# A change to a kernel

A Trainium2 kernel in raw Bass. Each change is traced through the code before it is run; then its result is given, and at the end why.

## The inputs

From the reference program:

~~~python
kernel_name = 'mk_prb_d2_jaxref_r8_d3ea71'
~~~

The reference program's inputs, by name, type and shape:

~~~text
L0_attn_x: float32 [8, 512, 128]
L0_attn_Wqkv: float32 [384, 128]
L0_attn_bqkv: float32 [384]
L0_attn_Wout: float32 [128, 128]
L0_attn_bout: float32 [128]
L0_attn_gamma: float32 [128]
L0_attn_beta: float32 [128]
L0_ffn_gate_w: float32 [8, 128]
L0_ffn_gate_up_w: float32 [8, 1024, 128]
L0_ffn_down_w: float32 [8, 128, 512]
L1_attn_Wz: float32 [2, 128, 128]
L1_attn_bz: float32 [2, 128]
L1_attn_Wh: float32 [2, 128, 128]
L1_attn_bh: float32 [2, 128]
L1_ffn_Wp: float32 [128, 128]
L1_ffn_sim_matrix: float32 [8, 128]
L1_ffn_temperature: float32 []
L1_ffn_W1: float32 [8, 128, 512]
L1_ffn_b1: float32 [8, 512]
L1_ffn_W2: float32 [8, 512, 128]
L1_ffn_b2: float32 [8, 128]
~~~

## The kernel

This version passes the check below. Parts that the changes do not touch are left out, as marked.

~~~python
import concourse.bass as bass
from concourse import mybir
from concourse.alu_op_type import AluOpType as ALU
from contextlib import ExitStack
P = 128
B, S, D = 8, 512, 128
NT = B * S // P
TPS = S // P
HT, HG = NT // 2, B // 2
H, HE = 16, 8
HV = HE + 1
QW = 2 * D + H * HV
E, F = 8, 512
FC = F // P
NBLK = 2 * NT + E - 1
NB = 2 * HT + E - 1
NS = 4
N0 = 2 * NB
ROW = D
FEAT_EPS = 1e-4
LN_EPS = 1e-5
NORM_EPS = 1e-12
LOADS = 4
TPL = NT // LOADS
NXG, NXT, NYB, NHT = 8, 3, 4, 3
NWS, W_AHEAD, T_AHEAD = 6, 4, 7
NEX = 8
LAG = 14
NX = NB + 12
BIG = 3.0e38
PIECE = 8
CHUNKS = 2 * HT // PIECE
DUMMY = 2 * NT * P
ROOT_SEED = float(0x5f3759df)
BEHIND = (1, 1, 2, 2)
RESULTS_AT = (None, 2, 3, 3)
RESULTS_ADD_AT = (5, 6, 8, 9)
STORE_AT = (13, 14, 15, 16)
# ... lines 39 to 57 stand in the diff
M_BANK, T_BANK, S_BANK = 3, 4, 7
class Chain:
    def __init__(self, engine, sem):
        self.engine, self.sem, self.n = engine, sem, 0
    def add(self, ins):
        ins.then_inc(self.sem, 1)
        self.n += 1
    def wait(self):
        self.engine.wait_ge(self.sem, self.n)
    def link(self, ins):
        self.add(ins)
        self.wait()
def after(engine, sem, n):
    if n > 0:
        engine.wait_ge(sem, n)
def uses(n, slots, slot):
    return len(range(slot, n, slots))
def build(nc, x_d, wqkv_d, bqkv_d, wout_d, bout_d, gamma_d, beta_d, gatew_d, gu_d, dw_d,
          wz_d, bz_d, wh_d, bh_d, wp_d, sim_d, temp_d, w1_d, b1_d, w2_d, b2_d, list0_d, list1_d, res_d, out_d):
    fp32, bf16 = mybir.dt.float32, mybir.dt.bfloat16
    i32, u32 = mybir.dt.int32, mybir.dt.uint32
    ACT = mybir.ActivationFunctionType
    AX = mybir.AxisListType
    ctx = ExitStack()
    with ctx:
# ... lines 83 to 88 left out
        x = sb("x", [P, NT * D])
        xn = sb("xn", [P, NT * ROW])
        xnT = sb("xnT", [P, NT * P])
# ... lines 92 to 94 left out
        big = sb("big", [P, NT * QW])
# ... lines 96 to 129 left out
        sim = sb("sim", [E, D])
        simn = sb("simn", [E, 4])
        simT = sb("simT", [P, E])
        st = sb("st", [P, NT * 6])
        sto = st
        ln = sb("ln", [P, 8 * NT])
        lg = sb("lg", [P, HT * E])
        rs = [sb(f"rs{k}", [P, HT]) for k in range(8)]
        r9 = sb("r9", [P, E + 1])
        r8 = [sb(f"r8_{k}", [P, E]) for k in range(5)]
        r8i = [sb(f"r8i_{k}", [P, E], i32) for k in range(2)]
# ... lines 141 to 143 left out
        dsti = [sb(f"dsti{k}", [P, 2 * HT], i32) for k in range(2)]
        base, low, away = (sb(f"dst_{k}", [P, 2 * HT]) for k in ("base", "low", "away"))
        rows = [sb(f"rows{k}", [P, NB], i32) for k in range(2)]
        tokens = [sb(f"tokens{k}", [P, NB], i32) for k in range(2)]
        slot_wgt = [sb(f"slot_wgt{k}", [P, NB]) for k in range(2)]
        bexf = sb("bexf", [1, NB])
        bex = [sb(f"bex{s}", [1, NB], i32) for s in range(NS)]
# ... lines 151 to 162 left out
        rank = scr[:, 7680:7936]
# ... lines 164 to 180 left out
        def result(r, p):
            return yr[r % HG][p] if r < HG * (NS - 1) else y_tail[r % HG][p]
# ... lines 183 to 189 left out
        xs_in = sems("xs_in", NS)
# ... lines 191 to 193 left out
        var_ready, sqrt_ready, rstd_ready = sem("var_ready"), sem("sqrt_ready"), sem("rstd_ready")
        o_rstd = sem("o_rstd")
# ... lines 196 to 229 left out
        SMALL = [(wqkv, wqkv_d), (wout, wout_d), (gatew, gatew_d), (wz, wz_d), (wh, wh_d), (wps[:, 0:D], wp_d),
                 (bzh[:, 0:2], bz_d), (bzh[:, 2:4], bh_d), (sim, sim_d),
# ... lines 232 to 236 left out
        res_rows = res_d[0:2 * NT * P, :].rearrange("(t p) d -> p t d", p=P)
# ... lines 238 to 269 left out
        def xn_wait(engine, l, g):
            if l == 0:
                engine.wait_ge(xn_pool, 2 * (g + 1))
                engine.wait_ge(xn_act, 2 * (g + 1))
            else:
                engine.wait_ge(xn_dve, (TPS - 1) * (g + 1))
                engine.wait_ge(xn_act, HT + g + 1)
# ... lines 277 to 286 left out
        def gru_slot(k):
            a, i = divmod(k, B)
            return GRU_FROM[a] + 2 * i
        def gru_units(slot, behind):
            return [k for k in range(2 * B) if gru_slot(k) + behind == slot]
        def gru_outs(slot, behind):
            return [g for g in range(B) if GRU_FROM[g // HG] + GRU_OUT_AFTER[g % HG] + behind == slot]
        @block.sync
        def _(sp):
            for k in range(LOADS):
                sp.dma_start(group(x, k, TPL), x_rows[:, k * TPL:(k + 1) * TPL, :]).then_inc(x_in[k], 16)
            def store_tokens(l, g):
                xn_wait(sp, l, g)
# ... lines 300 to 319 left out
            def stage_stored(s):
                for slot in range(NYB):
                    sp.wait_ge(y_out[slot], 16 * uses((s + 1) * NB, NYB, slot))
            def load_results(s, k):
# ... lines 324 to 327 left out
                if r == 0:
                    attention_read(NT - 8)
                if 1 <= s < NS - 1:
                    sp.wait_ge(list_psum, s + 2)
                if r < HG * (NS - 1):
                    after(sp, y_added, r - HG + 1)
                for p in range(2):
                    sp.dma_start(group(result(r, p), 0), res_rows[:, p * NT + g * TPS:p * NT + (g + 1) * TPS, :])\
                        .then_inc(y_in[k] if s < NS - 1 else y_last[k], 16)
# ... lines 337 to 349 left out
            for s in range(NS):
# ... lines 351 to 353 left out
                for b in range(NB):
                    if b + W_AHEAD < NB:
                        load_weights(s, b + W_AHEAD)
                    if s in (1, 2):
                        for k in range(HG):
                            if b == AT[s]["store"][k]:
# ... lines 360 to 363 left out
                    if s == 1 and 12 <= b < 12 + E:
                        e = b - 12
                        if e == 0:
                            attention_read(NT)
                            load_bias()
                        sp.dma_start(w2[:, e * F:(e + 1) * F], w2_d[:, e * F:(e + 1) * F]).then_inc(w2_in, 16)
                    if s == NS - 1 and b in STORE_AT:
                        store_out(STORE_AT.index(b))
            sp.wait_ge(gate_psum, NS * NB)
            for k in range(HG):
                load_results(NS - 1, k)
# ... lines 375 to 378 left out
        def _(pool):
# ... lines 380 to 382 left out
            c.wait()
            def select(t, pattern, base, mult, op, value):
                c.add(pool.affine_select(out=t, in_=t, compare_op=op, fill=value, base=base, pattern=pattern,
# ... lines 386 to 391 left out
            c.wait()
            select(blocks, [[HE, H], [0, HV]], HE - 1, -1, ALU.is_ge, 0.0)
            for to, pattern, first, mult in ((lane, [[1, P]], 0, 0), (block_at, [[P, NB]], 0, 0), (dummy_row, [[P, NB]], DUMMY, 1),
                                             (token_row, [[NT * P, 2], [P, HT]], -DUMMY, 1)):
                c.add(pool.iota(to[:], pattern, base=first, channel_multiplier=mult, allow_small_or_imprecise_dtypes=True))
            c.add(pool.iota(rev[:], [[-1, E]], base=E, channel_multiplier=0, allow_small_or_imprecise_dtypes=True))
            c.wait()
            pool.memset(r9[:, 0:1], 0.0).then_inc(consts_ready, 1)
            def normalise(k):
                pool.wait_ge(rstd_ready, k + 1)
                for t in range(k * TPL, (k + 1) * TPL, 2):
                    pool.tensor_scalar(xn[:, t * ROW:t * ROW + D], x[:, t * D:(t + 1) * D], ln[:, t:t + 1],
                                       ln[:, NT + t:NT + t + 1], ALU.subtract, ALU.mult).then_inc(xn_pool, 1)
            normalise(0)
            normalise(1)
            values = big[:].rearrange("p (t c) -> p t c", c=QW)[:, :, 2 * D:QW].rearrange("p t (h c) -> p t h c", c=HV)
            pool.memset(values[:, :, :, HE], 1.0).then_inc(ones_ready, 1)
            def fetch(n):
                s, b = divmod(n, NB)
                if b == 0:
                    pool.wait_ge(list_read, s + 1)
                    pool.wait_ge(xs_in[s], 16 * HG)
                after(pool, xgT_psum, n - NXG + 1)
                pool.indirect_dma_start(xg[n % NXG], None, stores[s % 2],
                                        bass.IndirectOffsetOnAxis(ap=tokens[s % 2][:, b:b + 1].bitcast(u32), axis=0))\
                    .then_inc(xg_in[n % NXG], 16)
            def put_result(n):
                pool.wait_ge(y_ready, n + 1)
                pool.indirect_dma_start(res_d, bass.IndirectOffsetOnAxis(ap=rows[n // NB % 2][:, n % NB:n % NB + 1].bitcast(u32), axis=0),
                                        yb[n % NYB], None).then_inc(y_out[n % NYB], 16)
            normalise(2)
            normalise(3)
            for n in range(T_AHEAD):
                fetch(n)
            for s in range(NS):
# ... lines 427 to 434 stand in the diff
                    if s == 1 and b == 9:
                        pool.wait_ge(prod_ready, NT)
                        pool.wait_ge(state_psum, B * (TPS - 1))
                        pool.wait_ge(qT_psum, B)
                        pool.memset(b2r, 0.0).then_inc(b2r_zero, 1)
                    if b >= 1:
                        put_result(n - 1)
        @block.tensor
        def _(pe):
            mm, xpose = nc.tensor.matmul, nc.tensor.transpose
            pe.wait_ge(consts_ready, 1)
            pe.wait_ge(small_in, NSMALL)
            def cols(j, n=P):
                return slice(j * n, (j + 1) * n)
            def to_channels(l, g):
                n = l * B + g
                xn_wait(pe, l, g)
                after(pe, xT_ready, n - 1)
                at = 4 * l + g % 2
                for j in range(TPS):
                    t = g * TPS + j
# ... lines 456 to 482 left out
            def ranks(s):
# ... lines 484 to 547 left out
            def attention_step(b):
# ... lines 549 to 551 left out
                if b == 0:
                    bias_wait(pe, NT // 2 - 1)
# ... lines 554 to 561 left out
                if b < NT:
                    running(b)
                    update(b)
            def routers():
                pe.wait_ge(simn_ready, 1)
                pe.wait_ge(prod_ready, NT)
                xpose(bank[4][:, 0:E], sim[:], ident[0:E, 0:E])
# ... lines 569 to 581 left out
            def boundary(s, b):
# ... lines 583 to 587 left out
                for k in range(HG):
                    if at["xT"][k] == b:
# ... lines 590 to 595 left out
                for k in range(HG):
                    if at["proj"][k] == b:
                        to_router(g0 + k)
                route_side(s, b)
            def route_side(s, b):
                if AT[s]["ranks"] == b:
                    ranks(s + 1)
                for k in range(CHUNKS):
                    if AT[s]["chunks"][k] == b:
# ... lines 605 to 645 left out
            def ffn(s):
# ... lines 647 to 651 left out
                for b in range(NB + behind):
# ... lines 653 to 661 left out
                    if s < 2 and b < NB:
                        attention_step(n - LAG)
                    if s == 0:
                        if b + QKV_FROM < NT // 2:
# ... lines 666 to 700 left out
            def recurrence(slot):
                for k in gru_units(slot, 0):
                    gru(k)
                for a in range(2):
                    if slot == GRU_FROM[a] + 8:
                        xpose_comb(a)
                for g in gru_outs(slot, 0):
# ... lines 708 to 711 left out
            ranks(0)
# ... lines 713 to 725 left out
        def _(act):
# ... lines 727 to 731 left out
            def root(l, k):
                act.wait_ge(var_ready, l * LOADS + k + 1)
                ts = slice(k * TPL, (k + 1) * TPL)
                fn(ln[:, 4 * NT:5 * NT][:, ts], ln[:, 3 * NT:4 * NT][:, ts], ACT.Sqrt).then_inc(sqrt_ready, 1)
            def normalise(l, t):
                act.wait_ge(rstd_ready, LOADS + t // HT + 1 if l else t // TPL + 1)
                fn(xn[:, t * ROW:t * ROW + D], x[:, t * D:(t + 1) * D], ACT.Identity, bias=ln[:, 2 * NT + t:2 * NT + t + 1],
                   scale=ln[:, NT + t:NT + t + 1]).then_inc(xn_act, 1)
# ... lines 740 to 758 left out
            def gap(s):
                act.wait_ge(gap_ready, s + 1)
                fn(rs[5][:], rs[4][:], ACT.Tanh, scale=0.5).then_inc(gap_tanh, 1)
            root(0, 0)
            for k in range(2):
                for t in range(k * TPL + 1, (k + 1) * TPL, 2):
                    normalise(0, t)
                if k == 0:
                    root(0, 1)
            evict_xT(0, 0)
            evict_xT(0, 1)
            root(0, 2)
            root(0, 3)
# ... lines 772 to 774 left out
            for t in range(HT + 1, NT, 2):
# ... lines 776 to 778 left out
            gap(0)
# ... lines 780 to 799 left out
            def o_norm(t):
                act.wait_ge(o_rstd, t // HT + 1)
                o = attn_o[:, t * D:(t + 1) * D]
                fn(o, o, ACT.Identity, bias=ln[:, 2 * NT + t:2 * NT + t + 1], scale=ln[:, NT + t:NT + t + 1])\
# ... lines 804 to 839 left out
            def boundary_evictions(s, b):
                at, a = AT[s], s - 1
                for k in range(HG):
                    if b == at["xT_evict"][k]:
                        evict_xT(1, a * HG + k)
                for k in range(HG):
                    if b == at["proj_evict"][k]:
                        evict_router(a * HG + k)
            def boundary(s, b):
                at, a = AT[s], s - 1
                for k in range(HG):
                    if b == at["theirs"][k]:
                        normalise(1, a * HT + k * TPS + TPS - 1)
                if b == at["gap"]:
                    gap(s + 1)
# ... lines 855 to 872 left out
            def ffn(s):
# ... lines 874 to 877 left out
                for b in range(NB + behind):
                    n = first + b
                    if s < 2 and b < NB:
                        attention_step(n - LAG - 1)
# ... lines 882 to 893 left out
                    if b < NB:
# ... lines 895 to 898 left out
                        for a in range(2):
                            if n == GRU_FROM[a] + 9:
                                evict_combT(a)
                    if s == 0:
                        for u in EXP_AT.get(b, ()):
                            exponentials(u)
                        if b == AT[0]["gap"]:
                            gap(1)
                    for t in range(NT):
                        a = t // HT
                        if s < 2 and b < NB and n == O_NORM_AT[a] + t % HT // O_NORM_TILES[a]:
                            o_norm(t)
                    if s in (1, 2):
                        boundary(s, b)
            for s in range(NS):
                ffn(s)
        @block.vector
        def _(dve):
            v = nc.vector
            c = Chain(dve, dve_step)
            def variances(stats, k0, k1):
                st6 = stats[:, k0 * 6:k1 * 6].rearrange("p (t k) -> p t k", k=6)
# ... lines 921 to 931 stand in the diff
                c.link(v.tensor_tensor(out=t, in0=t, in1=value, op=ALU.mult))
                c.link(v.tensor_scalar(t, t, -0.5, 1.5, ALU.mult, ALU.add))
# ... lines 934 to 968 stand in the diff
                    ts = range(k * TPL, (k + 1) * TPL, 2)
                else:
                    dve.wait_ge(rstd_ready, LOADS + k // HG + 1)
                    ts = range(k * TPS, (k + 1) * TPS - 1)
                for t in ts:
                    v.tensor_scalar(xn[:, t * ROW:t * ROW + D], x[:, t * D:(t + 1) * D], ln[:, t:t + 1],
                                    ln[:, NT + t:NT + t + 1], ALU.subtract, ALU.mult).then_inc(xn_dve, 1)
            def per_tile(a):
                return a[:].unsqueeze(2).to_broadcast([P, HT, E])
            def picks(s):
                eq_, cand, oh1, L2, oh2, scan, dest = rt
                revb = rev[:].unsqueeze(1).to_broadcast([P, HT, E])
                for scores, best, oh, r in ((lg[:], rs[0], oh1, rs[1]), (L2, rs[2], oh2, rs[3])):
                    yield v.tensor_reduce(out=best[:], in_=three(scores), axis=AX.X, op=ALU.max)
                    yield v.tensor_tensor(out=three(eq_), in0=three(scores), in1=per_tile(best), op=ALU.is_equal)
                    yield v.tensor_tensor(out=three(cand), in0=three(eq_), in1=revb, op=ALU.mult)
                    yield v.tensor_reduce(out=r[:], in_=three(cand), axis=AX.X, op=ALU.max)
                    yield v.tensor_tensor(out=three(oh), in0=three(cand), in1=per_tile(r), op=ALU.is_equal)
                    if oh is oh1:
                        yield v.scalar_tensor_tensor(out=L2, in0=oh1, scalar=-BIG, in1=lg[:], op0=ALU.mult, op1=ALU.add)
                v.tensor_tensor(out=m16[:].rearrange("p (e t) -> p t e", e=E), in0=three(oh1), in1=three(oh2),
                                op=ALU.add).then_inc(picks_ready, 1)
                v.tensor_tensor(out=rs[4][:], in0=rs[2][:], in1=rs[0][:], op=ALU.subtract).then_inc(gap_ready, 1)
            def places(s):
# ... lines 993 to 995 left out
                v.tensor_copy(rank, at[:, 0:2 * HT * E]).then_inc(ranks_read, 1)
                dve.wait_ge(ranks_read, s + 1)
                before, tot = rank[:, 0:HT * E], rank[:, HT * E:2 * HT * E]
                yield v.tensor_tensor_scan(out=scan, data0=ones[:], data1=tot, initial=0.0, op0=ALU.mult, op1=ALU.add)
                ends = scan.rearrange("p (e t) -> p e t", e=E)
                yield v.tensor_copy(r9[:, 1:E + 1], ends[:, :, HT - 1])
                yield v.tensor_tensor(out=r8[0][:], in0=r9[:, 1:E + 1], in1=r9[:, 0:E], op=ALU.subtract)
                yield v.tensor_scalar(r8i[0][:], r8[0][:], float(P - 1), None, ALU.add)
                sh = P.bit_length() - 1
                yield v.tensor_scalar(r8i[1][:], r8i[0][:], sh, sh, ALU.logical_shift_right, ALU.logical_shift_left)
                yield v.tensor_copy(r8[1][:], r8i[1][:])
                yield v.tensor_tensor_scan(out=r8[2][:], data0=ones[:, 0:E], data1=r8[1][:], initial=0.0,
                                           op0=ALU.mult, op1=ALU.add)
                yield v.tensor_tensor(out=r8[3][:], in0=r8[2][:], in1=r8[1][:], op=ALU.subtract)
                yield v.tensor_tensor(out=r8[4][:], in0=r8[3][:], in1=r9[:, 0:E], op=ALU.subtract)
                yield v.tensor_tensor(out=scan, in0=scan, in1=tot, op=ALU.subtract)
                yield v.tensor_tensor(out=scan, in0=scan, in1=before, op=ALU.add)
                yield v.tensor_tensor(out=dest.rearrange("p (e t) -> p e t", e=E), in0=ends,
# ... lines 1014 to 1016 left out
                c.add(v.tensor_scalar(w0, rs[5][:], -0.5, 0.5, ALU.mult, ALU.add))
                c.add(v.tensor_scalar(w1, rs[5][:], 0.5, 0.5, ALU.mult, ALU.add))
                for k, oh in enumerate((oh1, oh2)):
                    yield v.tensor_tensor(out=three(cand), in0=three(oh),
                                          in1=dest.rearrange("p (e t) -> p t e", e=E), op=ALU.mult)
                    yield v.tensor_reduce(out=dst[:, k * HT:(k + 1) * HT], in_=three(cand), axis=AX.X, op=ALU.add)
            def experts(s):
                eq_, cand, oh1, L2, oh2, scan, dest = rt
                w0, w1 = wgt[s % 2][:, 0:HT], wgt[s % 2][:, HT:2 * HT]
                yield v.tensor_tensor(out=three(cmpb), in0=block_at[0:1, :].unsqueeze(2).to_broadcast([1, NB, E]),
                                      in1=r8[2][0:1, :].unsqueeze(1).to_broadcast([1, NB, E]), op=ALU.is_ge)
                yield v.tensor_reduce(out=bexf[:], in_=three(cmpb), axis=AX.X, op=ALU.add)
                v.tensor_scalar(bex[s][:], bexf[:], float(E - 1), None, ALU.min).then_inc(blocks_ready, 1)
                if s >= 2:
                    after(dve, combT_psum, s - 2)
                    yield v.tensor_tensor(out=three(eq_), in0=three(oh1), in1=w0.unsqueeze(2).to_broadcast([P, HT, E]),
                                          op=ALU.mult)
                    yield v.tensor_tensor(out=three(cand), in0=three(oh2), in1=w1.unsqueeze(2).to_broadcast([P, HT, E]),
                                          op=ALU.mult)
                    c.wait()
                    v.tensor_tensor(out=comb, in0=eq_, in1=cand, op=ALU.add).then_inc(comb_ready, 1)
            def build_list(s):
# ... lines 1039 to 1044 left out
                if s >= 2:
                    dve.wait_ge(y_added, (s - 1) * HG)
                    dve.wait_ge(prod_ready, NT)
                yield v.tensor_copy(dsti[0][:], dst[:])
                yield v.tensor_scalar(dsti[1][:], dsti[0][:], sh, sh, ALU.logical_shift_right, ALU.logical_shift_left)
                yield v.tensor_copy(base[:], dsti[1][:])
                yield v.tensor_tensor(out=low[:], in0=dst[:], in1=base[:], op=ALU.subtract)
                yield v.scalar_tensor_tensor(out=away[:], in0=token_row[:], scalar=float(s % 2 * HT * P), in1=dst[:], op0=ALU.add,
                                             op1=ALU.subtract)
                for k in range(CHUNKS):
                    mine = slice(k * PIECE, (k + 1) * PIECE)
                    at, to = pick[:, mine, 0:NB], pick[:, mine, NB:2 * NB]
                    yield v.tensor_tensor(out=to, in0=block_at[:].unsqueeze(1).to_broadcast([P, PIECE, NB]),
                                          in1=per_token(base[:, mine], NB), op=ALU.is_equal)
                    yield v.tensor_tensor(out=at, in0=to, in1=per_token(away[:, mine], NB), op=ALU.mult)
                    yield v.tensor_tensor(out=to, in0=to, in1=per_token(wgt[s % 2][:, mine], NB), op=ALU.mult)
                    c.wait()
                    ins = v.tensor_tensor(out=hot[:, mine, :], in0=lane[:].unsqueeze(1).to_broadcast([P, PIECE, P]),
                                          in1=per_token(low[:, mine], P), op=ALU.is_equal)
                    ins.then_inc(list_built, 1)
                    yield True
            def read_list(s):
                dve.wait_ge(list_psum, s + 1)
                out = bank[(M_BANK, 7)[s // 2]]
                v.tensor_copy(slot_wgt[s % 2][:], out[:, NB:2 * NB])
                yield v.tensor_tensor(out=rows[s % 2][:], in0=out[:, 0:NB], in1=dummy_row[:], op=ALU.add)
                v.tensor_scalar(tokens[s % 2][:], rows[s % 2][:], HT * P - 1, None, ALU.bitwise_and).then_inc(list_read, 1)
            def advance(steps, n=99):
                for _ in range(n):
                    c.wait()
                    ins = next(steps, None)
                    if ins is None:
                        return
                    if ins is not True:
# ... lines 1079 to 1090 stand in the diff
            c.add(v.tensor_scalar(bzh2[:, 2:3], tempb[:], 0.0, 0.5, ALU.mult, ALU.add))
            c.add(v.tensor_scalar(wz[:, D:2 * D], wz[:, D:2 * D], -0.5, None, ALU.mult))
            c.add(v.tensor_scalar(wh[:, 0:D], wh[:, 0:D], 2.0, None, ALU.mult))
            c.add(v.tensor_scalar(wh[:, D:2 * D], wh[:, D:2 * D], -1.0, None, ALU.mult))
            c.add(v.reciprocal(rtemp[:], tempb[:]))
            v.tensor_scalar(bqkv_part, bqkvb, 1.0 / P, None, ALU.mult).then_inc(bias_spread, 1)
            def read_scores(a):
                dve.wait_ge(scored, (a + 1) * HG)
                v.tensor_copy(lg[:], bank[X_BANK][:, 0:HT * E]).then_inc(score_read, 1)
                dve.wait_ge(score_read, a + 1)
            def bias(u):
                dve.wait_ge(qkv_psum, u + 1)
                pair = QKV_BANKS[u % 2]
                src = ps[:, pair * 512:(pair + 2) * 512].rearrange("p (t c) -> p t c", t=2)
                v.tensor_tensor(out=pair_cols(u, 0, 2 * D), in0=src[:, :, 0:2 * D],
                                in1=bqkvb[:, 0:2 * D].unsqueeze(1).to_broadcast([P, 2, 2 * D]), op=ALU.add)
                for k in range(2):
                    ins = v.tensor_tensor(out=heads(value_cols(2 * u + k), HV)[:, :, 0:HE],
                                          in0=heads(src[:, k, 2 * D:3 * D]), in1=heads(bqkvb[:, 2 * D:3 * D]), op=ALU.add)
                ins.then_inc(qkv_biased, 1)
            def feature(u):
                qk = pair_cols(u, 0, 2 * D)
                dve.wait_ge(feat_exp, u + 1)
                v.tensor_scalar(qk, qk, FEAT_EPS, FEAT_EPS, ALU.add, ALU.max).then_inc(feat_max, 1)
                dve.wait_ge(feat_max, u + 1)
# ... lines 1116 to 1122 stand in the diff
            advance(build_list(0))
            advance(experts(0))
# ... lines 1125 to 1134 stand in the diff
                c.wait()
                v.tensor_tensor(out=pr.rearrange("p (h f e) -> p h f e", h=H, f=HV),
                                in0=tri_out.rearrange("p (h f e) -> p h f e", h=H, f=HV),
                                in1=heads(query_cols(t)).unsqueeze(2).to_broadcast([P, H, HV, HE]),
                                op=ALU.mult).then_inc(prod_ready, 1)
            def reduce(t):
                g, j = divmod(t, TPS)
                dve.wait_ge(prod_ready, t + 1)
                c.add(v.tensor_reduce(out=red[g % 2][:, j * H * HV:(j + 1) * H * HV], in_=heads(pr), axis=AX.X,
                                      op=ALU.add))
            def mask(t):
                g, j = divmod(t, TPS)
                if j == TPS - 1:
                    return
                dve.wait_ge(state_psum, g * (TPS - 1) + j + 1)
                after(dve, inter_psum, g)
                v.tensor_tensor(out=stt[j], in0=bank[S_BANK][:, 0:H * HV], in1=smask[:], op=ALU.mult).then_inc(state_ready, 1)
            def add_states(g):
                later = red[g % 2][:, H * HV:TPS * H * HV]
                dve.wait_ge(inter_psum, g + 1)
                c.wait()
                v.tensor_tensor(out=later, in0=later, in1=bank[M_BANK][:, 0:(TPS - 1) * H * HV], op=ALU.add)\
                    .then_inc(sums_ready, 1)
            def divide(g):
                sums = heads(red[g % 2], HV)
                dve.wait_ge(sums_ready, g + 1)
                c.link(v.tensor_scalar(den[:], sums[:, :, HE], FEAT_EPS * HE ** 0.5, None, ALU.add))
                c.link(v.reciprocal(den[:], den[:]))
                after(dve, aT_psum, g)
                v.tensor_tensor(out=heads(att), in0=sums[:, :, 0:HE], in1=den[:].unsqueeze(2).to_broadcast([P, TPS * H, HE]),
                                op=ALU.mult).then_inc(att_ready, 1)
            def evict_o(g):
                dve.wait_ge(o_psum, g + 1)
                v.tensor_tensor(out=group(attn_o, g), in0=group(bank[M_BANK], 0),
                                in1=boutb[:].unsqueeze(1).to_broadcast([P, TPS, D]), op=ALU.add).then_inc(o_ready, 1)
            def o_stats(g):
# ... lines 1171 to 1181 stand in the diff
                g, j = divmod(b, TPS)
                if j == 0 and 1 <= g <= B:
                    add_states(g - 1)
                if j == 1 and 1 <= g <= B:
                    divide(g - 1)
                if j == 3 and 1 <= g <= B:
# ... lines 1188 to 1196 stand in the diff
                    query(b)
                    mask(b)
                    reduce(b)
            def add_beta(g):
                xn_wait(dve, 0, g)
                c.wait()
                c.add(v.tensor_tensor(out=group(x, g), in0=group(x, g), in1=betab[:].unsqueeze(1).to_broadcast([P, TPS, D]),
                                      op=ALU.add))
            def add_attention(g, half):
                o = group(attn_o, g)
                c.wait()
                if half == 0:
                    dve.wait_ge(o_normed, (g + 1) * TPS)
# ... lines 1210 to 1216 stand in the diff
                    for half in range(2):
                        if slot == ADD_ATTENTION_AT[g] + half:
                            add_attention(g, half)
            def add_results(s, k):
                r = s * HG + k
                g = r % B
                if s < 2:
                    dve.wait_ge(attn_added, g + 1)
                else:
                    dve.wait_ge(gruT_added, g + 1)
                if s < NS - 1:
                    dve.wait_ge(y_in[k], 32 * (s + 1))
                else:
                    dve.wait_ge(y_last[k], 32)
                c.wait()
                xk = x[:, g * S:(g + 1) * S]
                c.link(v.tensor_tensor(out=xk, in0=xk, in1=result(r, 0), op=ALU.add))
                v.tensor_tensor(out=xk, in0=xk, in1=result(r, 1), op=ALU.add).then_inc(y_added, 1)
            def square_sums(g):
                dve.wait_ge(proj_ready, g + 1)
                k = g % HG
                v.tensor_reduce(out=rs[7][:, k * TPS:(k + 1) * TPS], in_=heads(sq[g % 2], D), axis=AX.X, op=ALU.add)\
                    .then_inc(proj_read, 1)
# ... lines 1240 to 1246 stand in the diff
            def boundary(s, b, steps):
                at, a = AT[s], s - 1
                if s == 1 and b == 8:
                    dve.wait_ge(simT_psum, 1)
                    v.tensor_copy(simT[:], bank[4][:, 0:E])
                    v.tensor_copy(wpT[:], bank[4][:, P:2 * P]).then_inc(simT_ready, 1)
                if s == 1 and b == 10:
                    dve.wait_ge(simT_psum, 2)
                    dve.wait_ge(b1T_psum, 1)
                    v.tensor_copy(b1T[:], bank[4][:, P:P + E * FC]).then_inc(b1T_ready, 1)
                    v.tensor_copy(wps[:, D:D + E], bank[4][:, 0:E]).then_inc(simT_ready, 1)
                for k in range(HG):
                    if b == at["add"][k]:
                        add_results(a, k)
                for k in range(2):
                    if b == at["moments"][k]:
# ... lines 1263 to 1271 stand in the diff
                for k in range(HG):
                    if b == at["squares"][k]:
                        square_sums(a * HG + k)
                if b == at["scaled"]:
                    router_scale(a)
                route_side(s, b, steps)
            def route_side(s, b, steps):
                at = AT[s]
                first, (choice, place, build) = at["build"], steps
                if b < at["ranked"]:
                    if b > at["scaled"]:
                        advance(choice, at["pace"])
                elif at["ranked"] <= b < first:
                    advance(place, at["pace"])
                elif b == first:
                    advance(place)
                    advance(build, 5)
                elif first < b <= first + CHUNKS:
                    advance(build, 4)
                elif b == at["listed"]:
                    advance(build)
                    advance(read_list(s + 1))
                elif b == at["listed"] + 1:
                    advance(experts(s + 1))
            def head_side(b):
                if b in FEATURES_AT:
# ... lines 1298 to 1305 stand in the diff
                dve.wait_ge(up_psum, n + 1)
                dve.wait_ge(act_ready, n + 1)
                after(dve, y_psum, n - NHT + 1)
                v.tensor_tensor(out=hT[n % NHT], in0=bank[U_BANK], in1=fa[n % 2], op=ALU.mult).then_inc(hT_ready, 1)
            def inner_bias(n, e):
                dve.wait_ge(gate_psum, n + 1)
                dve.wait_ge(hT_ready, n - 1)
                v.tensor_tensor(out=fa[n % 2].rearrange("p (c t) -> p c t", c=FC),
                                in0=bank[(G_BANK, U_BANK)[n % 2]].rearrange("p (c t) -> p c t", c=FC),
                                in1=b1T[:, bass.ds(e * FC, FC)].unsqueeze(2).to_broadcast([P, FC, P]),
                                op=ALU.add).then_inc(pre_ready, 1)
            def gru_step(k):
                l, g = order[k]
                s = k % 2
                dve.wait_ge(gru_act, k + 1)
                v.scalar_tensor_tensor(out=gs[s], in0=bank[5 + k % 2], scalar=bzh2[:, l:l + 1], in1=gs[s],
                                       op0=ALU.add, op1=ALU.max).then_inc(gru_read, 1)
                dve.wait_ge(gru_read, k + 1)
                c.link(v.scalar_tensor_tensor(out=gz[s], in0=ga[s], scalar=-1.0, in1=gs[s], op0=ALU.add, op1=ALU.mult))
                if l:
                    after(dve, gruT_psum, g - 1)
                elif unit[0, g] >= 2 and (1, g - 2) in unit:
# ... lines 1328 to 1335 left out
            def recurrence(slot):
                for k in gru_units(slot, 3):
                    gru_step(k)
                for g in gru_outs(slot, 1):
                    gru_add(g)
            def ffn(s):
                first = s * NB
                steps = (picks(s + 1), places(s + 1), build_list(s + 1)) if s < NS - 1 else None
# ... lines 1344 to 1348 left out
                for b in range(NB):
# ... lines 1350 to 1354 left out
                    if s < 2:
                        attention_step(n - LAG)
                    if s == 0:
                        head_side(b)
                        route_side(0, b, steps)
                    elif s < NS - 1:
                        boundary(s, b, steps)
                    elif b in RESULTS_ADD_AT:
                        add_results(NS - 2, RESULTS_ADD_AT.index(b))
# ... lines 1364 to 1371 left out
            for k in range(HG):
                add_results(NS - 1, k)
def kernel(**inputs):
    import numpy as _np
    import concourse.bacc as _bacc
    from concourse import mybir as _mybir
    from concourse.bass_utils import run_bass_kernel_spmd as _run
    a = {k: _np.asarray(v) for k, v in inputs.items()}
    wqkv = a["L0_attn_Wqkv"]
    laid = {
# ... lines 1382 to 1391 left out
        "wp": a["L1_ffn_Wp"].T, "sim": a["L1_ffn_sim_matrix"], "temp": a["L1_ffn_temperature"].reshape(1),
        "w1": a["L1_ffn_W1"].transpose(1, 0, 2).reshape(128, -1), "b1": a["L1_ffn_b1"].reshape(-1),
        "w2": a["L1_ffn_W2"].reshape(8, 4, 128, 128).transpose(2, 0, 1, 3).reshape(128, -1),
        "b2": a["L1_ffn_b2"].reshape(-1),
# ... lines 1396 to 1405 left out
    args.append(nc.dram_tensor("results", ((2 * NT + NBLK) * P, D), f32, kind="Internal").ap())
    args.append(nc.dram_tensor("out", (B, S, D), f32, kind="ExternalOutput").ap())
    build(nc, *args)
    return _run(nc, [arrays], core_ids=[0]).results[0]["out"]
~~~

## The check

Each version is built for the chip and then run in the instruction-level simulator with its race detector on. The run must end, and the outputs must be finite and agree with the reference within bounds. A version can fail by a data race, a semaphore race, a deadlock, NaN or inf, wrong values, a read of memory that it has not written, or a refusal by the build. The simulator fills memory that was never written with NaN and refuses most reads of bytes that still belong to an earlier tile.

## Change 1, to the kernel above

~~~diff
--- before.py
+++ after.py
@@ -39,19 +39,20 @@
 QKV_FROM = 4
 FEATURES_AT = (0, 1, 2, 3, 12, 13) + tuple(range(15, 35, 2))
 EXP_AT = {7: range(4, 10), 20: range(10, 16)}
-O_SCALES_AT = (LAG + 21, LAG + 37)
-O_NORM_AT = (LAG + 22, LAG + 39)
+O_SCALES_AT = (range(LAG + 21, LAG + 25), range(LAG + 40, LAG + 44))
+O_NORM_AT = (LAG + 25, LAG + 44)
+ROUTER_NORM_AT = range(16, 21)
 O_NORM_TILES = (4, 2)
-ADD_ATTENTION_AT = (LAG + 23, LAG + 25, LAG + 27, LAG + 29, NB + 31, NB + 33, NB + 35, NB + 37)
+ADD_ATTENTION_AT = (LAG + 26, LAG + 28, LAG + 30, LAG + 32, NB + 31, NB + 33, NB + 35, NB + 37)
 ADD_BETA_AT = (4, 5, 6, 12, 2 * NB, 2 * NB + 1, 2 * NB + 2, 2 * NB + 3)
 AT = {0: dict(scaled=-1, pace=6, ranks=2, gap=3, ranked=3, build=6, chunks=(8, 9, 10, 11), listed=12),
-      1: dict(add=(5, 7, 9, 10), moments=(10, 11), scales=12, mine=(13, 13, 14, 14), theirs=(13, 13, 14, 14), store=(15, 16, 16, 17),
-              xT=(14, 14, 15, 15), xT_evict=(15, 15, 16, 16), proj=(15, 16, 17, 18), proj_evict=(16, 17, 18, 19),
-              squares=(16, 17, 18, 19), scaled=19, pace=7, ranks=22, gap=22, ranked=23, build=25, chunks=(27, 28, 29, 30), listed=31),
-      2: dict(add=(5, 6, 8, 9), moments=(7, 10), scales=12, mine=(13, 14, 15, 15), theirs=(13, 14, 15, 15), store=(16, 17, 18, 18),
-              xT=(14, 15, 16, 16), xT_evict=(15, 16, 17, 17), proj=(15, 16, 17, 18), proj_evict=(16, 17, 18, 19),
-              squares=(16, 17, 18, 19), scaled=19, pace=5, ranks=23, gap=23, ranked=24, build=27, chunks=(29, 30, 31, 32), listed=33)}
-GRU_FROM = (NB + 25, 3 * NB - 4)
+      1: dict(add=(5, 7, 9, 10), moments=(11, 12), scales=(13, 14, 15), mine=(16, 16, 17, 17), theirs=(16, 16, 17, 17), store=(18, 19, 19, 20),
+              xT=(17, 17, 18, 18), xT_evict=(18, 18, 19, 19), proj=(18, 19, 20, 21), proj_evict=(19, 20, 21, 22),
+              squares=(19, 20, 21, 22), scaled=22, pace=7, ranks=25, gap=25, ranked=26, build=28, chunks=(30, 31, 32, 33), listed=34),
+      2: dict(add=(5, 6, 8, 9), moments=(10, 11), scales=(12, 13, 14), mine=(15, 15, 16, 16), theirs=(15, 15, 16, 16), store=(17, 18, 18, 19),
+              xT=(16, 16, 17, 17), xT_evict=(17, 17, 18, 18), proj=(17, 18, 19, 20), proj_evict=(18, 19, 20, 21),
+              squares=(18, 19, 20, 21), scaled=21, pace=6, ranks=25, gap=25, ranked=26, build=28, chunks=(30, 31, 32, 33), listed=34)}
+GRU_FROM = (NB + 27, 3 * NB - 4)
 GRU_OUT_AFTER = (10, 13, 16, 18)
 QKV_BANKS = (4, 6)
 G_BANK, U_BANK, X_BANK, Y_BANK = 0, 1, 2, 3
@@ -427,8 +428,12 @@
                 for b in range(NB + 1):
                     n = s * NB + b
                     i = n - LAG
-                    if b < NB and n + T_AHEAD < NS * NB:
+                    if b < NB - T_AHEAD:
                         fetch(n + T_AHEAD)
+                    elif s < NS - 1:
+                        for k in range(T_AHEAD):
+                            if b == NB - 4 + k // 2:
+                                fetch((s + 1) * NB + k)
                     if s < 2 and b < NB:
                         if 0 <= i + 2 < NT and by_pool(i + 2):
                             outer(pool, i + 2).then_inc(kvx_pool, 1)
@@ -921,11 +926,11 @@
                 mean, var, a, b2, m2 = (ln[:, k * NT + k0:k * NT + k1] for k in (0, 3, 5, 6, 7))
                 c.add(v.tensor_tensor(out=a, in0=st6[:, :, 1], in1=st6[:, :, 4], op=ALU.add))
                 c.add(v.tensor_tensor(out=b2, in0=st6[:, :, 1], in1=st6[:, :, 4], op=ALU.subtract))
-                c.link(v.tensor_tensor(out=m2, in0=st6[:, :, 2], in1=st6[:, :, 5], op=ALU.add))
+                yield v.tensor_tensor(out=m2, in0=st6[:, :, 2], in1=st6[:, :, 5], op=ALU.add)
                 c.add(v.tensor_scalar(mean, a, 0.5, None, ALU.mult))
-                c.link(v.tensor_tensor(out=b2, in0=b2, in1=b2, op=ALU.mult))
-                c.link(v.scalar_tensor_tensor(out=m2, in0=b2, scalar=D / 4.0, in1=m2, op0=ALU.mult, op1=ALU.add))
-                return v.tensor_scalar(var, m2, 1.0 / D, LN_EPS, ALU.mult, ALU.add)
+                yield v.tensor_tensor(out=b2, in0=b2, in1=b2, op=ALU.mult)
+                yield v.scalar_tensor_tensor(out=m2, in0=b2, scalar=D / 4.0, in1=m2, op0=ALU.mult, op1=ALU.add)
+                yield v.tensor_scalar(var, m2, 1.0 / D, LN_EPS, ALU.mult, ALU.add)
             def inverse_root(r, root, value, t):
                 c.link(v.reciprocal(r, root))
                 c.link(v.tensor_tensor(out=t, in0=r, in1=r, op=ALU.mult))
@@ -934,35 +939,37 @@
                 c.link(v.tensor_tensor(out=r, in0=r, in1=t, op=ALU.mult))
             def inverse_root_bits(r, value, t, half):
                 c.add(v.tensor_scalar(half, value, -0.5, None, ALU.mult))
-                c.link(v.tensor_scalar(t.bitcast(i32), value.bitcast(i32), 1, None, ALU.logical_shift_right))
-                c.link(v.tensor_scalar(r.bitcast(i32), t.bitcast(i32), -1.0, ROOT_SEED, ALU.mult, ALU.add))
+                yield v.tensor_scalar(t.bitcast(i32), value.bitcast(i32), 1, None, ALU.logical_shift_right)
+                yield v.tensor_scalar(r.bitcast(i32), t.bitcast(i32), -1.0, ROOT_SEED, ALU.mult, ALU.add)
                 for _ in range(3):
-                    c.link(v.tensor_tensor(out=t, in0=r, in1=r, op=ALU.mult))
-                    c.link(v.tensor_tensor(out=t, in0=t, in1=half, op=ALU.mult))
-                    c.link(v.scalar_tensor_tensor(out=r, in0=t, scalar=1.5, in1=r, op0=ALU.add, op1=ALU.mult))
-            def rstds(k0, k1, bits=False):
+                    yield v.tensor_tensor(out=t, in0=r, in1=r, op=ALU.mult)
+                    yield v.tensor_tensor(out=t, in0=t, in1=half, op=ALU.mult)
+                    yield v.scalar_tensor_tensor(out=r, in0=t, scalar=1.5, in1=r, op0=ALU.add, op1=ALU.mult)
+            def rstds(k0, k1):
                 mean, rstd, shift, var, root, t = (ln[:, k * NT + k0:k * NT + k1] for k in (0, 1, 2, 3, 4, 5))
-                if bits:
-                    c.wait()
-                    inverse_root_bits(rstd, var, t, root)
-                else:
-                    inverse_root(rstd, root, var, t)
+                inverse_root(rstd, root, var, t)
                 return v.scalar_tensor_tensor(out=shift, in0=mean, scalar=-1.0, in1=rstd, op0=ALU.mult, op1=ALU.mult)
-            def moments(l, k):
+            def half_scales(a, ready):
+                k0, k1 = a * HT, (a + 1) * HT
+                mean, rstd, shift, var, half, t = (ln[:, k * NT + k0:k * NT + k1] for k in (0, 1, 2, 3, 4, 5))
+                yield from variances(st, k0, k1)
+                yield from inverse_root_bits(rstd, var, t, half)
+                v.scalar_tensor_tensor(out=shift, in0=mean, scalar=-1.0, in1=rstd, op0=ALU.mult, op1=ALU.mult)\
+                    .then_inc(ready, 1)
+            def moments(k):
                 for t in range(k * TPL, (k + 1) * TPL):
                     c.add(v.bn_stats(st[:, t * 6:(t + 1) * 6], x[:, t * D:(t + 1) * D]))
+            def first_variances(k):
+                moments(k)
+                steps = variances(st, k * TPL, (k + 1) * TPL)
+                for _ in range(3):
+                    c.wait()
+                    c.add(next(steps))
                 c.wait()
-                last = variances(st, k * TPL, (k + 1) * TPL)
-                if l == 0:
-                    last.then_inc(var_ready, 1)
-                else:
-                    c.add(last)
-            def scales(l, k):
-                if l == 0:
-                    dve.wait_ge(sqrt_ready, k + 1)
-                    rstds(k * TPL, (k + 1) * TPL).then_inc(rstd_ready, 1)
-                else:
-                    rstds(k * HT, (k + 1) * HT, bits=True).then_inc(rstd_ready, 1)
+                next(steps).then_inc(var_ready, 1)
+            def first_scales(k):
+                dve.wait_ge(sqrt_ready, k + 1)
+                rstds(k * TPL, (k + 1) * TPL).then_inc(rstd_ready, 1)
             def normalise(l, k):
                 if l == 0:
                     dve.wait_ge(rstd_ready, k + 1)
@@ -1079,12 +1086,12 @@
                         c.add(ins)
             for k in range(2):
                 dve.wait_ge(x_in[k], 16)
-                moments(0, k)
-            scales(0, 0)
-            scales(0, 1)
+                first_variances(k)
+            first_scales(0)
+            first_scales(1)
             for k in range(2, 4):
                 dve.wait_ge(x_in[k], 16)
-                moments(0, k)
+                first_variances(k)
             dve.wait_ge(small_in, NSMALL)
             c.link(v.tensor_scalar(bzh2[:, 0:2], bzh[:, 2:4], 2.0, 1.0, ALU.mult, ALU.add))
             c.add(v.tensor_scalar(bzh[:], bzh[:], 0.5, None, ALU.mult))
@@ -1116,7 +1123,7 @@
                 v.scalar_tensor_tensor(out=qk, in0=ex[u % NEX].rearrange("p (t c) -> p t c", t=2), scalar=1.0, in1=qk,
                                        op0=ALU.min, op1=ALU.add).then_inc(feat_ready, 1)
             for k in (2, 3):
-                scales(0, k)
+                first_scales(k)
             read_scores(0)
             advance(picks(0))
             advance(places(0))
@@ -1125,10 +1132,10 @@
             read_scores(1)
             advance(read_list(0))
             def router_norm():
-                c.link(v.tensor_tensor(out=rank[0:E, 0:D], in0=sim[:], in1=sim[:], op=ALU.mult))
-                c.link(v.tensor_reduce(out=simn[:, 3:4], in_=rank[0:E, 0:D], axis=AX.X, op=ALU.add))
-                c.link(v.tensor_scalar(simn[:, 0:1], simn[:, 3:4], NORM_EPS * NORM_EPS, None, ALU.max))
-                inverse_root_bits(simn[:, 2:3], simn[:, 0:1], simn[:, 1:2], simn[:, 3:4])
+                yield v.tensor_tensor(out=rank[0:E, 0:D], in0=sim[:], in1=sim[:], op=ALU.mult)
+                yield v.tensor_reduce(out=simn[:, 3:4], in_=rank[0:E, 0:D], axis=AX.X, op=ALU.add)
+                yield v.tensor_scalar(simn[:, 0:1], simn[:, 3:4], NORM_EPS * NORM_EPS, None, ALU.max)
+                yield from inverse_root_bits(simn[:, 2:3], simn[:, 0:1], simn[:, 1:2], simn[:, 3:4])
                 v.tensor_scalar(sim[:], sim[:], simn[:, 2:3], None, ALU.mult).then_inc(simn_ready, 1)
             def query(t):
                 dve.wait_ge(tri_psum, t + 1)
@@ -1171,11 +1178,6 @@
                 dve.wait_ge(o_ready, g + 1)
                 for t in range(g * TPS, (g + 1) * TPS):
                     c.add(v.bn_stats(sto[:, t * 6:(t + 1) * 6], attn_o[:, t * D:(t + 1) * D]))
-            def o_scales(a):
-                xn_wait(dve, 0, (a + 1) * HG - 1)
-                c.wait()
-                c.add(variances(sto, a * HT, (a + 1) * HT))
-                rstds(a * HT, (a + 1) * HT, bits=True).then_inc(o_rstd, 1)
             def attention_step(b):
                 if b < -2:
                     return
@@ -1188,9 +1190,6 @@
                     evict_o(g - 1)
                 if j == 0 and 2 <= g <= B + 1:
                     o_stats(g - 2)
-                for a in range(2):
-                    if b + LAG == O_SCALES_AT[a]:
-                        o_scales(a)
                 if b + 2 < NT and not by_pool(b + 2):
                     outer(v, b + 2).then_inc(kvx_ready, 1)
                 if 0 <= b < NT:
@@ -1210,7 +1209,15 @@
                     c.add(v.tensor_tensor(out=o, in0=o, in1=gammab[:].unsqueeze(1).to_broadcast([P, TPS, D]), op=ALU.mult))
                 else:
                     v.tensor_tensor(out=group(x, g), in0=group(x, g), in1=o, op=ALU.add).then_inc(attn_added, 1)
+            norm = router_norm()
+            out_norm = [half_scales(a, o_rstd) for a in range(2)]
+            second_norm = [half_scales(a, rstd_ready) for a in range(2)]
             def residual(slot):
+                for a in range(2):
+                    if slot in O_SCALES_AT[a]:
+                        if slot == O_SCALES_AT[a][0]:
+                            xn_wait(dve, 0, (a + 1) * HG - 1)
+                        advance(out_norm[a], 4)
                 for g in range(B):
                     if slot == ADD_BETA_AT[g]:
                         add_beta(g)
@@ -1240,7 +1247,8 @@
             def router_scale(a):
                 dve.wait_ge(proj_read, (a + 1) * HG)
                 c.link(v.tensor_scalar(rs[0][:], rs[7][:], NORM_EPS * NORM_EPS, None, ALU.max))
-                inverse_root_bits(rs[1][:], rs[0][:], rs[3][:], rs[2][:])
+                for ins in inverse_root_bits(rs[1][:], rs[0][:], rs[3][:], rs[2][:]):
+                    c.link(ins)
                 c.link(v.tensor_scalar(rs[3][:], rs[1][:], rtemp[:], None, ALU.mult))
                 c.link(v.tensor_tensor(out=three(lg[:]), in0=three(lg[:]),
                                        in1=rs[3][:].unsqueeze(2).to_broadcast([P, HT, E]), op=ALU.mult))
@@ -1263,9 +1271,9 @@
                         dve.wait_ge(y_added, a * HG + 2 * (k + 1))
                         if k == 0:
                             dve.wait_ge(xs_in[a], 16 * HG)
-                        moments(1, 2 * a + k)
-                if b == at["scales"]:
-                    scales(1, a)
+                        moments(2 * a + k)
+                if b in at["scales"]:
+                    advance(second_norm[a], 6)
                 for k in range(HG):
                     if b == at["mine"][k]:
                         normalise(1, a * HG + k)
@@ -1298,8 +1306,8 @@
                     feature(FEATURES_AT.index(b))
                 if b + QKV_FROM < NT // 2:
                     bias(b + QKV_FROM)
-                if b == 13:
-                    router_norm()
+                if b in ROUTER_NORM_AT:
+                    advance(norm, 3)
             def load_expert(s, b):
                 return dve.value_load(bex[s][0:1, b:b + 1], min_val=0, max_val=E - 1)
             def product(n):
~~~

### Trace

1. The diff, in order.
- Constants: `O_SCALES_AT` becomes two ranges of slots. `O_NORM_AT`, `ADD_ATTENTION_AT`, most of `AT[1]` and `AT[2]`, and `GRU_FROM[0]` (NB+25 to NB+27) move. `ROUTER_NORM_AT` is new.
- Pool: five of the last seven fetches of each stage but the last move (`xg`, `xg_in`, `tokens`, `list_read`).
- `variances` and `inverse_root_bits` become generators. `half_scales`, `first_variances` and `first_scales` replace the old callers (`ln`, `st`, `var_ready`, `rstd_ready`, `o_rstd`).
- `router_norm` becomes a generator over `rank`, `simn` and `sim`.
- `o_scales` leaves `attention_step`, and its work goes to `residual`.
- `router_scale` loops with `c.link`. `boundary` and `head_side` call `advance`.

2. Sizes: NT=32, HT=16, HG=4, TPS=4, CHUNKS=4, NB=32+7=39, LAG=14. Stage 1 begins at n=39 and stage 2 at n=78.

3. Do the fetches cover each block once, in order? `if b < NB - T_AHEAD` covers b=0..31 and gives blocks 7..38. Then `b == NB - 4 + k // 2` gives k=0,1 at b=35, k=2,3 at 36, k=4,5 at 37 and k=6 at 38. The last stage fetches 7..38 only. The initial `range(T_AHEAD)` gives 0..6. Coverage is exact, and b=39 fetches nothing.

4. Can a moved fetch wait for ever? At b=35 the wait is `list_read, s + 1` of the next stage. It is met by `advance(read_list(s + 1))` at DVE b=34 (b=12 in stage 0). The list needs PE chunks at b=30..33, earlier than 34. The slot guard for k=6 asks `xgT_psum` for (s+1)·39−1, a count that blocks of the running stage supply. `put_result(n - 1)` follows the fetch in the same trip and concerns an earlier block. The order of waits closes on the printed lines.

5. Does each generator run to its end? `advance` does `c.wait()` and then `next`.
- `variances` yields 4 and `inverse_root_bits` yields 2+9=11, so `half_scales` needs 16 calls, the last issuing the `then_inc(ready, 1)`. `out_norm` gets 4 slots × 4 = 16, exactly enough. `second_norm` gets 3 × 6 = 18.
- `norm` has 3+11 yields plus the final instruction, so 15 calls. ROUTER_NORM_AT is 5 slots × 3 = 15, exactly enough.
All three finish, and each increment is issued once.

6. Is every read after write inside them waited for? `c.add(a)`, `c.add(b2)` and the yielded `m2` are independent. The next resume follows `c.wait()`, so `mean` from `a` and `b2*b2` are safe. `half` is added before the first yield and first read several resumes later. The last `shift` reads `mean` and `rstd` after the wait at the 16th call. In `first_variances` three `next` calls are each preceded by `c.wait()` and then added. A fourth wait precedes the one with `var_ready`. In `router_scale`, `c.link(ins)` runs before the generator resumes. The `half` instruction added inside is counted by the next link. The chain closes.

7. Do interleaved generators share storage? Both families use the same `ln` columns for equal `a`. `out_norm[0]` runs at n=35..38 and `second_norm[0]` at n=52..54. ACT reads the former for `o_norm` at n=39..42, and DVE waits `o_normed, (g + 1) * TPS` at 40, 42, 44 and 46, before 52. `out_norm[1]` runs at 54..57, on columns 16..31, so the shared slot 54 does not collide. Its ACT readers are at 58..65. DVE waits for them at 70..76, and `second_norm[1]` starts at 78+12=90. The older readers of `ln` are covered by `xn_wait(dve, 0, (a + 1) * HG - 1)` at the first slot.

8. Are the statistics complete? `o_stats(g - 2)` runs at attention steps 8, 12, 16 and 20 for groups 0..3, that is n=22..34, before 35. Groups 4..7 are at n=38, 42, 46 and 50, before 54. `moments` overwrites `st` tiles 0..15 at n=50 and 51, long after `out_norm[0]` read them at 35. Tiles 16..31 are rewritten at 88 and 89.

9. Does a DVE self-wait hang? `add_results` in stage 1 is at n=44, 46, 48 and 49 and needs `attn_added` 1..4. Those increments come from half 1 at slots 41, 43, 45 and 47. Group 3 has two trips of margin. `moments` at b=11 needs `y_added` 2 (b=7), and at b=12 needs 4 (b=10). Stage 2 has 10 and 11 against adds at 6 and 9.

10. Boundary order, stage 1: scales 13..15, mine 16, xT 17, evict 18, proj 18..21, evict 19..22, squares 19..22, scaled 22. Inside DVE `boundary`, squares precede `router_scale`, so b=22 is in order. With stage 2 the sequence is 12..14, 15, 16, 17, 17..20, 18..21, 21. Two transposes in one trip go to banks 4 and 5 by `4 * l + g % 2`. The third waits `xT_ready, n - 1`, for the first eviction, which ACT reaches without the third transpose.

11. Route pacing: `picks` has 11 yields plus a final call, 12 in all. Stage 1 gives b=23..25 × 7 = 21 and stage 2 gives b=22..25 × 6 = 24. `gap` and `ranks` at b=25 find `gap_ready` and `picks_ready` coming. `place` is drained at b=28 by `advance(place)`. `build` gets 5 calls at 28 and then 4 per trip at 29..32, one chunk each, and PE chunks are at 30..33. The list is read at 34.

12. Does moving `GRU_FROM[0]` suffice for the combine transpose? `xpose_comb(0)` is at slot 39+27+8=74. `comb` is written by `experts(2)` at b=35, n=74: the same trip, where it was formerly DVE 71 against PE 72. A cycle here needs DVE, before `boundary` in trip 74, to wait, directly or through another engine, on a PE instruction issued after `xpose_comb(0)`. The printed DVE work before it is `attention_step(60)`, past the 32 tiles. The lines 1350 to 1354 and PE's placement of `recurrence` are left out, so no cycle is shown. For a=1, the write is at n=113 and the transpose at 121.

13. PSUM neighbours: DVE copies the ranks at b=26, and the first recurrence matmul on bank 5 or 6 is at b=27, one trip apart instead of two. The bank of the ranks and the guard are left out. The Trainium skill's PSUM page says two engines in one bank and quadrant at once collide, so an order must come from a wait; nothing printed shows its absence. List 2 uses bank 7; the last `mask` read of it lies near n=45, before b=30.

14. `router_norm` now uses `rank[0:E, 0:D]` at b=16 of stage 0. `places(1)` used `rank` at b=3..4, and the next `places` is at stage 1 b=26. `routers()` waits `simn_ready` and also `prod_ready, NT`, which comes in stage 1. Nothing printed writes `rank` in between. Other users of `scr` there are left out.

15. Weighing: the call counts, `ln` and `st` lifetimes, fetch coverage and boundary order all close. The riskiest new access is `second_norm[0]` rewriting the `ln` columns ACT read for `o_norm`, closed by `dve.wait_ge(o_normed, (g + 1) * TPS)`. What remains is the tight trip at slot 74 (a hang) and the rank bank at b=26/27 (a race), neither shown by a printed line. A pass is the forecast.

Verdict before the run: it passes the check (chance of passing: 71 in 100).

### Result

The version passed the check. It also gave the right result on a Trainium2 chip.

## Why change 1 passed

A near version deadlocked:

~~~text
DeadlockException: Deadlock detected!
simulate(): machine quiescent with 10 timeline(s) still parked — deadlock:
  Core 0: ACT is stuck at I-14292 (Activation, kernel.py:808): o_rstd (Sem130) is 0 and must be >= 1. Nothing found on this core adds to it.
  Core 0: SP is stuck at I-19245 (FusedRegOps, just before kernel.py:319): up_psum (Sem189) is 42 and must be >= 43. PE I-6955 (Matmult, kernel.py:635) would add 1, but comes 29 instructions after I-19662, where PE is stuck; 35 more instructions would add to it.
[cut]
~~~

From that version to this one:

~~~diff
--- before.py
+++ after.py
@@ -40,9 +40,9 @@
 FEATURES_AT = (0, 1, 2, 3, 12, 13) + tuple(range(15, 35, 2))
 EXP_AT = {7: range(4, 10), 20: range(10, 16)}
-O_SCALES_AT = (range(LAG + 21, LAG + 26), range(LAG + 40, LAG + 45))
-O_NORM_AT = (LAG + 26, LAG + 45)
+O_SCALES_AT = (range(LAG + 21, LAG + 25), range(LAG + 40, LAG + 44))
+O_NORM_AT = (LAG + 25, LAG + 44)
 ROUTER_NORM_AT = range(16, 21)
 O_NORM_TILES = (4, 2)
-ADD_ATTENTION_AT = (LAG + 27, LAG + 28, LAG + 30, LAG + 32, NB + 31, NB + 33, NB + 35, NB + 37)
+ADD_ATTENTION_AT = (LAG + 26, LAG + 28, LAG + 30, LAG + 32, NB + 31, NB + 33, NB + 35, NB + 37)
 ADD_BETA_AT = (4, 5, 6, 12, 2 * NB, 2 * NB + 1, 2 * NB + 2, 2 * NB + 3)
 AT = {0: dict(scaled=-1, pace=6, ranks=2, gap=3, ranked=3, build=6, chunks=(8, 9, 10, 11), listed=12),
@@ -53,5 +53,5 @@
               xT=(16, 16, 17, 17), xT_evict=(17, 17, 18, 18), proj=(17, 18, 19, 20), proj_evict=(18, 19, 20, 21),
               squares=(18, 19, 20, 21), scaled=21, pace=6, ranks=25, gap=25, ranked=26, build=28, chunks=(30, 31, 32, 33), listed=34)}
-GRU_FROM = (NB + 25, 3 * NB - 4)
+GRU_FROM = (NB + 27, 3 * NB - 4)
 GRU_OUT_AFTER = (10, 13, 16, 18)
 QKV_BANKS = (4, 6)
@@ -1218,5 +1218,5 @@
                         if slot == O_SCALES_AT[a][0]:
                             xn_wait(dve, 0, (a + 1) * HG - 1)
-                        advance(out_norm[a], 3)
+                        advance(out_norm[a], 4)
                 for g in range(B):
                     if slot == ADD_BETA_AT[g]:
@@ -1274,5 +1274,5 @@
                         moments(2 * a + k)
                 if b in at["scales"]:
-                    advance(second_norm[a], 5)
+                    advance(second_norm[a], 6)
                 for k in range(HG):
                     if b == at["mine"][k]:
~~~

The easiest place to break is the number of `next` calls given to `half_scales`. Its last instruction, the one with `.then_inc(ready, 1)`, follows every yield. `variances` yields 4, and `inverse_root_bits` yields 2 + 3·3 = 11. That makes 15 yields, so only a 16th call issues the increment. `advance` stops silently once its `n` is used up.

In this version `O_SCALES_AT[a]` has 4 slots and `advance(out_norm[a], 4)` makes exactly 16 calls. `advance(second_norm[a], 6)` over three slots allows up to 18.

The near version had 5 slots with `advance(out_norm[a], 3)`, which is 15 calls. `var` and `rstd` were computed, but the `shift` instruction and its increment were never issued. The message fits: ACT waits for `o_rstd` at least 1, it is 0, and "Nothing found on this core adds to it". SP's `up_psum` wait is likely downstream, since PE is parked too.

`advance(second_norm[a], 5)` over three slots was also 15 calls, so `rstd_ready` would likely have been missed next (not run on its own). The deciding rule, a generator's tail runs only on the call after its last yield, comes from the code.

The trace in hindsight. Step 5 decided it: "4 slots × 4 = 16, exactly enough", with 18 for `second_norm` and 15 for `norm`; all three recount correctly. Step 15 names the `ln` rewrite as riskiest, while the near version broke on the call count.

Step 13's "lies near n=45" is approximate, not false: `mask` returns at j = 3, so its last read is tile 30, at n = 44, still before b=30 of stage 1 (n=69).

Steps 12, 13 and 14 left doubts on left-out lines. The run shows no hang at slot 74. The simulator reports no race on the ranks' bank or on `rank`; its pass alone does not clear the chip, where the result was right. Step 10's "ACT reaches without the third transpose" also rested partly on left-out lines.

To carry over. When straight-line code becomes a generator advanced a fixed number of calls per slot, count its yields plus one for the tail, and check that slots times calls reaches that number, above all where the tail carries the semaphore increment.
